# A change to a kernel

A Trainium2 kernel in raw Bass. Each change is traced through the code before it is run; then its result is given, and at the end why.

## The inputs

From the reference program:

~~~python
kernel_name = 'mk_cond_seq_d2_seqx_r8_6b625c'
~~~

The reference program's inputs, by name, type and shape:

~~~text
x: float32 [16, 128, 144]
cond_1152: float32 [16, 144]
L0_cond_Wq: float32 [144, 144]
L0_cond_Wk: float32 [144, 144]
L0_cond_Wv: float32 [144, 144]
L0_cond_Wp: float32 [144, 144]
L0_cond_bp: float32 [144]
L0_cond_W1: float32 [144, 576]
L0_cond_b1: float32 [576]
L0_cond_W2: float32 [576, 144]
L0_cond_b2: float32 [144]
L0_cond_Wa: float32 [144, 864]
L0_cond_ba: float32 [864]
L1_cond_W_qkv: float32 [144, 432]
L1_cond_b_qkv: float32 [432]
L1_cond_W_proj: float32 [144, 144]
L1_cond_b_proj: float32 [144]
L1_cond_W_fc1: float32 [144, 576]
L1_cond_b_fc1: float32 [576]
L1_cond_W_fc2: float32 [576, 144]
L1_cond_b_fc2: float32 [144]
L1_cond_W_ada: float32 [144, 864]
L1_cond_b_ada: float32 [864]
~~~

## The kernel

This version passes the check below. Parts that the changes do not touch are left out, as marked.

~~~python
from contextlib import ExitStack
import concourse.bass as bass
from concourse import mybir
F32 = mybir.dt.float32
F16 = mybir.dt.float16
BF16 = mybir.dt.bfloat16
ALU = mybir.AluOpType
ACT = mybir.ActivationFunctionType
AX_X = mybir.AxisListType.X
B, T, D = 16, 128, 144
H = 16
HD = D // H
FF = 4 * D
EPS = 1e-6
PAIRS = B // 4
TOK = 2 * T
NJ, NG = 4, 4
SLOT = 128 // NJ
PARTS = 3 * HD
MROW = PARTS
MS = 64.0
UNITS = 2 * NJ
NPROB = 4
CH = 4
KR = 109
CAT = CH * KR
QK, VC = 2 * NG * 128, D
WCOLS = QK + VC + FF
WS = 16.0
HALF = D // 2
FCH = (FF + 127) // 128
FLAST = FF - 128 * (FCH - 1)
MOD = 6 * D
MREP = 96
WAY = ([("norm_stats", 0, 0.0), ("norm_rows", 0, 2.0), ("norm_parts", 0, 3.0), ("turn_h", 0, 4.2), ("v", 0, 6.0)]
# ... lines 36 to 43 left out
       + [("turn_h", 1, 35.7)] + [("hidden", i, 37.5 + i) for i in range(3)]
       + [("mlp_out", 0, 41.0)])
SPAN = 45.0
LAG = 22.5
def first_row(stream, pair):
    return 2 * (PAIRS * stream + pair)
def at(pair, per_pair, k):
    return pair * per_pair + k
def wait(eng, sem, value):
    if not (isinstance(value, int) and value <= 0):
        eng.wait_ge(sem, value)
def two_layer_kernel(nc, x, c_rep, w_cat, w_proj, w_fc2, w_ada, wmask, qkmask, batch_sel, out):
    ctx = ExitStack()
    with ctx:
        def sb(name, shape, dt):
            return ctx.enter_context(nc.sbuf_tensor(name, shape, dt))
        def sem(name):
            return ctx.enter_context(nc.semaphore(name))
        def per_layer(make, name):
            return [make(f"{name}{l}") for l in range(2)]
        ident = sb("ident", [128, 128], F32)
        ident16 = sb("ident16", [128, 128], F16)
        identb = sb("identb", [128, 128], BF16)
        causal = sb("causal", [128, NG, 128], BF16)
        sel = sb("sel", [MREP, B, 128], BF16)
        selc = sb("selc", [MREP, B], F32)
        wmask_sb = sb("wmask_sb", [KR, CH], F32)
        qkmask_sb = sb("qkmask_sb", [128, 2], F32)
        c_sb = sb("c_sb", [HALF + 1, 2, MREP], F32)
        sc_sb = sb("sc_sb", [HALF + 1, 2, MREP], F32)
        w_raw = sb("w_raw", [KR, CH, WCOLS], F32)
        w_t = sb("w_t", [KR, WCOLS], F16)
        w16 = [sb(f"w16_{l}", [KR, CH, WCOLS], F16) for l in range(2)]
        wp_sb = [sb(f"wp_sb{l}", [HALF + 1, 2, D], F32) for l in range(2)]
        w2_sb = [sb(f"w2_sb{l}", [128, FCH, D], F32) for l in range(2)]
        wa_sb = [sb(f"wa_sb{l}", [HALF + 1, 2, MOD], F32) for l in range(2)]
        mod_f = [sb(f"mod_f{l}", [MREP, MOD], F32) for l in range(2)]
        mod_r = sb("mod_r", [MREP, MOD], F32)
        mod_b = [sb(f"mod_b{l}", [MREP, MOD], BF16) for l in range(2)]
        x_in = [sb(f"x_in{l}", [128, 2, D], F32) for l in range(2)]
        x_mid = [sb(f"x_mid{l}", [128, 2, D], F32) for l in range(2)]
        x_next = [sb(f"x_next{l}", [128, 2, D], F32) for l in range(2)]
        x_fin = [sb(f"x_fin{l}", [128, 2, D], F32) for l in range(2)]
# ... lines 87 to 99 left out
        qkT = [sb(f"qkT{l}", [128, 2 * NG, TOK], F16) for l in range(2)]
# ... lines 101 to 108 left out
        ffT = [sb(f"ffT{l}", [128, FCH, TOK], F32) for l in range(2)]
        ps = [ctx.enter_context(nc.psum_tensor(f"ps{l}", [128, 4, 512], F32)) for l in range(2)]
        const_in, sel_in, c_in = sem("const_in"), sem("sel_in"), sem("c_in")
        wraw_in = per_layer(sem, "wraw_in")
        wa_in, wp_in = per_layer(sem, "wa_in"), per_layer(sem, "wp_in")
        zeroed, ident_ok, consts_ok, ones_ok = sem("zeroed"), sem("ident_ok"), sem("consts_ok"), sem("ones_ok")
        sel_ok, silu_ok = sem("sel_ok"), sem("silu_ok")
        w_lo = per_layer(sem, "w_lo")
        w_ok = per_layer(sem, "w_ok")
        ada_ps, ada_sb = per_layer(sem, "ada_ps"), per_layer(sem, "ada_sb")
        ada_one, ada_split = per_layer(sem, "ada_one"), per_layer(sem, "ada_split")
        mod_ok = per_layer(sem, "mod_ok")
        x_loaded, y_stored = per_layer(sem, "x_loaded"), per_layer(sem, "y_stored")
        mod_ps = per_layer(sem, "mod_ps")
        st_done = per_layer(sem, "st_done")
        aggr_begun = per_layer(sem, "aggr_begun")
# ... lines 125 to 154 left out
        xmid_ok = per_layer(sem, "xmid_ok")
# ... lines 156 to 158 left out
        block = ctx.enter_context(nc.Block())
        lead = [(t + l * SPAN, 0, l, name, k) for l in range(2) for name, k, t in WAY]
        follow = [(t + LAG, 1, l, name, k) for t, _, l, name, k in lead]
        within = sorted(lead + [e for e in follow if e[0] < 2 * SPAN])
        over = sorted((t - 2 * SPAN, st, l, name, k) for t, st, l, name, k in follow if t >= 2 * SPAN)
        def turns(eng, step):
            for _, st, l, name, k in within:
                step(name, k, l, st, 0, l)
            with eng.Fori(1, PAIRS) as i:
                for t, st, l, name, k in sorted(within + [(t, 2, l, name, k) for t, _, l, name, k in over]):
                    if st == 2:
                        step(name, k, l, 1, i - 1, 2 * (i - 1) + l)
                    else:
                        step(name, k, l, st, i, 2 * i + l)
            for _, st, l, name, k in over:
                step(name, k, l, st, PAIRS - 1, 2 * (PAIRS - 1) + l)
        @block.sync
        def _(sp):
            sp.dma_start(c_sb[:, :, :], c_rep).then_inc(c_in, 16)
            sp.dma_start(wmask_sb[:, :], wmask).then_inc(const_in, 16)
            sp.dma_start(qkmask_sb[:, :], qkmask).then_inc(const_in, 16)
            sp.dma_start(selc[:, :], batch_sel).then_inc(sel_in, 16)
            for st in range(2):
                sp.sem_inc(y_stored[st], 16)
            for l in range(2):
                sp.dma_start(wa_sb[l][:, :, :], w_ada[l]).then_inc(wa_in[l], 16)
                if l == 1:
                    sp.wait_ge(w_ok[0], CH)
                sp.dma_start(w_raw[:, :, :], w_cat[l]).then_inc(wraw_in[l], 16)
                sp.dma_start(wp_sb[l][:, :, :], w_proj[l]).then_inc(wp_in[l], 16)
                sp.dma_start(w2_sb[l][:, :, :], w_fc2[l]).then_inc(wp_in[l], 16)
            def step(stage, k, layer, st, it, turn):
                if stage == "maxima":
                    b = k
                    sp.wait_ge(mT_sb[st], at(turn, 2, b + 1))
                    sp.dma_start(qkT[st][MROW:128:SLOT, 0:NG, b * T:(b + 1) * T],
                                 mrow[st][b][:, :, :]).then_inc(m_moved[st][b], 16)
                if stage == "mlp_out" and layer == 1:
                    sp.wait_ge(xout_ok[st], at(turn, 1, 1))
                    sp.dma_start(out[bass.ds(first_row(st, it), 2), :, :].rearrange("b t d -> t b d"),
                                 x_fin[st][:, :, :]).then_inc(y_stored[st], 16)
            turns(sp, step)
            for st in range(2):
                sp.wait_ge(y_stored[st], at(PAIRS, 16, 16))
        @block.gpsimd
        def _(pool):
            nc.gpsimd.memset(ident[:, :], 0.0).then_inc(zeroed, 1)
            nc.gpsimd.memset(causal[:, :, :], 0.0).then_inc(zeroed, 1)
            nc.gpsimd.memset(minus_half[:, :], -0.5).then_inc(zeroed, 1)
            nc.gpsimd.memset(eps_sb[:, :], EPS).then_inc(zeroed, 1)
            pool.wait_ge(zeroed, 4)
            nc.gpsimd.affine_select(out=ident[:, :], in_=ident[:, :], compare_op=ALU.not_equal, fill=1.0,
                                    base=0, pattern=[[-1, 128]], channel_multiplier=1).then_inc(ident_ok, 1)
            nc.gpsimd.affine_select(out=causal[:, :, :], in_=causal[:, :, :], compare_op=ALU.is_ge, fill=-1e30,
                                    base=0, pattern=[[0, NG], [-1, 128]], channel_multiplier=1).then_inc(ident_ok, 1)
            def step(stage, k, layer, st, it, turn):
                if stage == "norm_stats" and k == 0 and layer == 0:
                    wait(pool, xmid_ok[st], at(turn, 1, -1))
                    pool.dma_start(x_in[st][:, :, :],
                                   x[bass.ds(first_row(st, it), 2), :, :].rearrange("b t d -> t b d")
                                   ).then_inc(x_loaded[st], 16)
                if stage == "norm_stats":
                    n = k
                    pool.wait_ge(mv_done[st], at(turn, 4, 2 * n + 2))
                    nc.gpsimd.tensor_tensor(veps[st][:, :], mv[st][:, :, 1], eps_sb[:, :], ALU.add).then_inc(veps_done[st], 1)
                    pool.wait_ge(veps_done[st], at(turn, 2, n + 1))
                    nc.gpsimd.tensor_tensor(rstd[st][:, :], veps[st][:, :], minus_half[:, :], ALU.pow).then_inc(rstd_done[st], 1)
                if stage == "weight" and layer == 0:
                    pool.wait_ge(exp_ok[st], at(turn, UNITS, k + 1))
                    pool.sem_inc(cut_begun[st], 1)
                    p = probs[st][:, k % NPROB, :, :]
                    nc.gpsimd.affine_select(out=p, in_=p, compare_op=ALU.is_ge, fill=0.0, base=0,
                                            pattern=[[0, NG], [1, 128]],
                                            channel_multiplier=-1).then_inc(cut_ok[st], 1)
            turns(pool, step)
        @block.scalar
        def _(act):
            act.wait_ge(c_in, 16)
            act.wait_ge(ones_ok, 1)
            nc.scalar.activation(sc_sb[0:HALF, :, :], c_sb[0:HALF, :, :], ACT.Silu).then_inc(silu_ok, 1)
            act.wait_ge(ident_ok, 2)
            nc.scalar.copy(ident16[:, :], ident[:, :]).then_inc(consts_ok, 1)
            nc.scalar.copy(identb[:, :], ident[:, :]).then_inc(consts_ok, 1)
            act.wait_ge(const_in, 32)
            for l in range(2):
                act.wait_ge(ada_ps[l], 1)
                nc.scalar.copy(mod_f[l][:, :].rearrange("p (a n) -> p a n", a=2),
                               ps[l][0:MREP, 0:2, 0:MOD // 2]).then_inc(ada_sb[l], 1)
                act.wait_ge(wraw_in[l], 16)
                for k in range(CH):
                    if CH * l + k > 0:
                        act.wait_ge(w_ok[(CH * l + k - 1) // CH], (CH * l + k - 1) % CH + 1)
                    nc.scalar.activation(w_t[:, :], w_raw[:, k, :], ACT.Copy,
                                         scale=wmask_sb[:, k:k + 1]).then_inc(w_lo[l], 1)
            def step(stage, k, layer, st, it, turn):
                if stage == "turn_h":
                    n = k
                    bank = 2 if n == 0 else 0
                    act.wait_ge(hT_ps[st], at(turn, 2, n + 1))
                    if n == 0:
                        wait(act, f_ps[st], at(turn, 3, 0))
# ... lines 260 to 302 left out
                if stage == "hidden":
# ... lines 304 to 309 left out
                    else:
                        o = ffT[st][0:FLAST, FCH - 1, :]
                        i = ps[st][0:FLAST, 3, 0:TOK]
                    nc.scalar.activation(o, i, func, scale=1.0 / WS).then_inc(f_sb[st], 1)
            turns(act, step)
        @block.vector
        def _(dve):
            nc.vector.memset(sc_sb[:, :, :], 1.0).then_inc(ones_ok, 1)
            for l in range(2):
                nc.vector.memset(h_cat[l][:, :, 3 * D:CAT], 1.0).then_inc(ones_ok, 1)
                nc.vector.memset(v_aug[l][:, :, :, HD], 1.0).then_inc(ones_ok, 1)
                nc.vector.memset(o_nat[l][:, :, :, HALF], 1.0).then_inc(ones_ok, 1)
                nc.vector.memset(ffT[l][64:128, FCH - 1, :], 1.0).then_inc(ones_ok, 1)
            dve.wait_ge(sel_in, 16)
            nc.vector.tensor_copy(sel[:, :, :], selc[:, :].unsqueeze(2).broadcast_to([MREP, B, 128])).then_inc(sel_ok, 1)
            dve.wait_ge(const_in, 32)
            def modulation(l):
                f, r, p = mod_f[l], mod_r, mod_b[l]
                if l == 1:
                    dve.wait_ge(mod_ok[0], 1)
                dve.wait_ge(ada_sb[l], 1)
                scales = f[:, :].rearrange("p (a s n) -> p a s n", a=2, s=3)[:, :, 1, :]
                nc.vector.tensor_scalar(scales, scales, 1.0, None, ALU.add).then_inc(ada_one[l], 1)
                dve.wait_ge(ada_one[l], 1)
                nc.vector.tensor_copy(p[:, :], f[:, :]).then_inc(ada_split[l], 1)
                dve.wait_ge(ada_split[l], 1)
                for q in (32, 64):
                    nc.vector.tensor_tensor(r[q:q + 32, :], f[q:q + 32, :], p[q:q + 32, :],
                                            ALU.subtract).then_inc(ada_split[l], 1)
                dve.wait_ge(ada_split[l], 3)
                for q in (32, 64):
                    nc.vector.tensor_copy(p[q:q + 32, :], r[q:q + 32, :]).then_inc(ada_split[l], 1)
                dve.wait_ge(ada_split[l], 5)
                nc.vector.tensor_tensor(f[64:96, :], r[64:96, :], p[64:96, :],
                                        ALU.subtract).then_inc(ada_split[l], 1)
                dve.wait_ge(ada_split[l], 6)
                nc.vector.tensor_copy(p[64:96, :], f[64:96, :]).then_inc(mod_ok[l], 1)
            for l in range(2):
                modulation(l)
                for k in range(CH):
                    dve.wait_ge(w_lo[l], k + 1)
                    nc.vector.scalar_tensor_tensor(out=w16[l][:, k, :], in0=w_raw[:, k, :], scalar=WS,
                                                   in1=w_t[:, :], op0=ALU.mult, op1=ALU.subtract).then_inc(w_ok[l], 1)
            def norm_stats(st, turn, n, x_sb, mod_at):
                for b in range(2):
                    nc.vector.bn_stats(out=stats[st][:, b, :], in_=x_sb[:, b, :]).then_inc(st_done[st], 1)
                dve.wait_ge(st_done[st], at(turn, 4, 2 * n + 2))
                dve.sem_inc(aggr_begun[st], 1)
                for b in range(2):
                    nc.vector.bn_aggr(out=mv[st][:, b, :], in_=stats[st][:, b, :]).then_inc(mv_done[st], 1)
                dve.wait_ge(mv_done[st], at(turn, 4, 2 * n + 2))
                dve.wait_ge(mod_ps[st], at(turn, 2, n + 1))
                for b in range(2):
                    nc.vector.scalar_tensor_tensor(out=ln_t[st][:, b, :], in0=x_sb[:, b, :], scalar=mv[st][:, b, 0:1],
                                                   in1=mod_at(b)[:, D:2 * D], op0=ALU.subtract,
                                                   op1=ALU.mult).then_inc(t_done[st], 1)
# ... lines 366 to 380 left out
            def residual(st, turn, n, x_sb, x_out, done):
                nc.vector.tensor_copy(gated[st][:, :, :],
                                      ps[st][:, 1, 0:2 * D].rearrange("p (b d) -> p b d", b=2)).then_inc(gated_ok[st], 1)
                dve.wait_ge(gated_ok[st], at(turn, 4, 2 * n + 1))
                nc.vector.tensor_tensor(gated[st][:, :, :], ps[st][:, 0, 0:2 * D].rearrange("p (b d) -> p b d", b=2),
                                        gated[st][:, :, :], ALU.mult).then_inc(gated_ok[st], 1)
                dve.wait_ge(gated_ok[st], at(turn, 4, 2 * n + 2))
                nc.vector.tensor_tensor(x_out[:, :, :], x_sb[:, :, :], gated[st][:, :, :], ALU.add).then_inc(done, 1)
            def step(stage, k, layer, st, it, turn):
                x_sb = ((x_in, x_next)[layer], x_mid)[k % 2][st]
                first = 2 * k
                if stage == "norm_stats":
                    if k == 1:
                        dve.wait_ge(xmid_ok[st], at(turn, 1, 1))
                    elif layer == 0:
                        dve.wait_ge(x_loaded[st], at(it, 16, 16))
                    else:
                        dve.wait_ge(xout_ok[st], at(turn, 1, 0))
                    norm_stats(st, turn, k, x_sb, lambda b: ps[st][:, first + b, :])
                if stage == "norm_rows":
                    norm_rows(st, turn, k, lambda b: ps[st][:, first + b, :])
                if stage == "norm_parts":
                    norm_parts(st, turn, k)
                if stage == "qk":
                    dve.wait_ge(qk_hi[st], at(turn, 4, k + 1))
                    wait(dve, st_ps[st], at(turn, UNITS, 0))
                    nc.vector.scalar_tensor_tensor(
                        out=qkT[st][:, 2 * k:2 * k + 2, :].rearrange("p g t -> p (g t)"),
                        in0=ps[st][:, k, :], scalar=1.0 / WS, in1=qk_lo[st][:, k, :],
                        op0=ALU.mult, op1=ALU.subtract).then_inc(qk_ok[st], 1)
                if stage == "score":
                    b, j = k // NJ, k % NJ
                    dve.wait_ge(s_ps[st], at(turn, UNITS, k + 1))
                    nc.vector.tensor_reduce(mx[st][:, b, j, :], ps[st][:, k % 4, :].rearrange("p (g k) -> p g k", g=NG),
                                            AX_X, ALU.max).then_inc(mx_ok[st], 1)
                    if j == NJ - 1:
                        dve.wait_ge(mx_ok[st], at(turn, UNITS, k + 1))
                        wait(dve, mT_ps[st], at(turn, 2, 0))
                        nc.vector.tensor_scalar(mneg[st][:, b, :, :], mx[st][:, b, :, :].rearrange("p j g -> p g j"),
                                                -1.0 / MS, None, ALU.mult).then_inc(mneg_ok[st], 1)
                if stage == "by_query":
                    b = k
                    dve.wait_ge(on_ps[st], at(turn, 2, b + 1))
                    heads = ps[st][:, 3 - b, :].rearrange("p (h s) -> p h s", h=H)
                    nc.vector.reciprocal(out=rden[st][:, b, :], in_=heads[:, :, HD]).then_inc(rden_ok[st], 1)
                    dve.wait_ge(rden_ok[st], at(turn, 2, b + 1))
                    wait(dve, onT_ps[st], at(turn, 2, 0))
                    for c in range(2):
                        hs = slice(c * H // 2, (c + 1) * H // 2)
                        nc.vector.tensor_tensor(
                            o_nat[st][:, b, c, 0:HALF].rearrange("p (h d) -> p h d", d=HD), heads[:, hs, 0:HD],
                            rden[st][:, b, hs].unsqueeze(2).broadcast_to([128, H // 2, HD]),
                            ALU.mult).then_inc(on_ok[st], 1)
                if stage == "project":
                    dve.wait_ge(pj_ps[st], at(turn, 1, 1))
                    residual(st, turn, 0, (x_in, x_next)[layer][st], x_mid[st], xmid_ok[st])
                if stage == "mlp_out":
                    dve.wait_ge(y_ps[st], at(turn, 1, 1))
                    if layer == 0:
                        residual(st, turn, 1, x_mid[st], x_next[st], xout_ok[st])
                    else:
                        dve.wait_ge(y_stored[st], at(it, 16, 16))
                        residual(st, turn, 1, x_mid[st], x_fin[st], xout_ok[st])
            turns(dve, step)
        @block.tensor
        def _(pe):
            pe.wait_ge(silu_ok, 1)
            for l in range(2):
                pe.wait_ge(wa_in[l], 16)
                for n in range(2):
                    for c in range(2):
                        last = nc.tensor.matmul(ps[l][0:MREP, n, 0:MOD // 2], sc_sb[:, c, :],
                                                wa_sb[l][:, c, n * MOD // 2:(n + 1) * MOD // 2],
                                                start=(c == 0), stop=(c == 1))
                last.then_inc(ada_ps[l], 1)
            pe.wait_ge(sel_ok, 1)
            pe.wait_ge(consts_ok, 2)
            pe.wait_ge(ones_ok, 9)
            def modulation(layer, st, it, at_b, cols):
                for b in range(2):
                    n = cols.stop - cols.start
                    last = nc.tensor.matmul(at_b(b), sel[:, bass.ds(first_row(st, it) + b, 1), :].rearrange("p a t -> p (a t)"),
                                            mod_b[layer][:, cols], start=True, stop=True)
                return last
            def transpose_h(st, bank):
                dst = ps[st][0:KR, bank, :].bitcast(F16).rearrange("p (c t) -> p c t", c=CH)
                for b in range(2):
                    for c in range(CH):
                        last = nc.tensor.transpose(dst[:, c, b * T:(b + 1) * T],
                                                   h_cat[st][:, b, c * KR:(c + 1) * KR], ident16[:, :])
                return last
            def stacked(out, layer, st, cols):
                for c in range(CH):
                    last = nc.tensor.matmul(out, w16[layer][:, c, cols], hT[st][:, c, :], start=(c == 0), stop=(c == CH - 1))
                return last
# ... lines 476 to 491 left out
            def scores_by_key(st, u):
                b, r = u // NJ, SLOT * (u % NJ)
                ts = slice(b * T, (b + 1) * T)
                for g in range(NG):
                    last = nc.tensor.matmul(ps[st][:, u % 2, g * 128:(g + 1) * 128],
                                            qkT[st][r:r + PARTS + 1, NG + g, ts], qkT[st][r:r + PARTS + 1, g, ts],
                                            start=True, stop=True, skip_group_check=True)
                last.then_inc(st_ps[st], 1)
            def values(st, u):
                b, j = u // NJ, u % NJ
                for g in range(NG):
                    last = nc.tensor.matmul(ps[st][SLOT * j:SLOT * j + HD + 1, 2, g * 128:(g + 1) * 128],
                                            v_aug[st][:, b, NJ * g + j, :], probs[st][:, u % NPROB, g, :],
                                            start=True, stop=True, skip_group_check=True)
                last.then_inc(av_ps[st], 1)
# ... lines 507 to 520 left out
            def step(stage, k, layer, st, it, turn):
# ... lines 522 to 525 left out
                if stage == "turn_h":
                    pe.wait_ge(hcat_ok[st], at(turn, 2, k + 1))
                    transpose_h(st, 2 if k == 0 else 0).then_inc(hT_ps[st], 1)
                if stage == "v":
                    pe.wait_ge(hT_sb[st], at(turn, 2, 1))
                    pe.wait_ge(w_ok[layer], CH)
                    for b in range(2):
                        for c in range(CH):
                            last = nc.tensor.matmul(ps[st][:, 3, b * D:(b + 1) * D], hT[st][:, c, b * T:(b + 1) * T],
                                                    w16[layer][:, c, QK:QK + D], start=(c == 0), stop=(c == CH - 1))
                    last.then_inc(v_ps[st], 1)
                if stage == "qk":
                    if k == 3:
# ... lines 539 to 574 left out
                if stage == "project":
# ... lines 576 to 585 left out
                    modulation(layer, st, it, lambda b: ps[st][:, 2 + b, 0:2 * D],
                               slice(3 * D, 5 * D)).then_inc(mod_ps[st], 1)
                if stage == "hidden":
                    if k == 0:
                        pe.wait_ge(hT_sb[st], at(turn, 2, 2))
                    for m in range(2 * k, min(2 * k + 2, FCH)):
                        rows = 128 if m < FCH - 1 else FLAST
                        w0 = QK + D + 128 * m
                        last = stacked(ps[st][0:rows, 1 + k, (m % 2) * TOK:(m % 2 + 1) * TOK], layer, st,
                                       slice(w0, w0 + rows))
                    last.then_inc(f_ps[st], 1)
                if stage == "mlp_out":
                    pe.wait_ge(f_sb[st], at(turn, 3, 1))
                    modulation(layer, st, it, lambda b: ps[st][:, 1, b * D:(b + 1) * D], slice(5 * D, 6 * D))
                    pe.wait_ge(f_sb[st], at(turn, 3, 3))
                    for b in range(2):
                        for m in range(FCH):
                            rows = 128 if m < FCH - 1 else FLAST + 1
                            last = nc.tensor.matmul(ps[st][:, 0, b * D:(b + 1) * D], ffT[st][0:rows, m, b * T:(b + 1) * T],
                                                    w2_sb[layer][0:rows, m, :], start=(m == 0), stop=(m == FCH - 1))
                    last.then_inc(y_ps[st], 1)
            turns(pe, step)
def _layout(inputs):
    import numpy as np
    f = {k: np.asarray(v) for k, v in inputs.items()}
    def slots(w, third):
        w = w.reshape(-1, NG, NJ, HD)
        o = np.zeros((w.shape[0], NG, NJ, SLOT), w.dtype)
        for p in range(3):
            o[..., p * HD:(p + 1) * HD] = w
        o[..., MROW] = third
        return o.reshape(w.shape[0], -1)
    def cat(wq, wk, wv, w1, bq, bk, bv, b1):
        w = np.concatenate([slots(wq, 0), slots(wk, 0), wv, w1], axis=1)
        hi = np.concatenate([slots(bq[None], 0), slots(bk[None], MS), bv[None], b1[None]], axis=1)
        lo = np.concatenate([slots(bq[None], 0), slots(bk[None], MS), bv[None], b1[None]], axis=1)
        rows = np.concatenate([w, w, w, hi, lo, np.zeros((CAT - 3 * D - 2, WCOLS), w.dtype)], axis=0)
        return np.ascontiguousarray(rows.reshape(CH, KR, WCOLS).transpose(1, 0, 2))
    def halves(w, bias):
        o = np.zeros((HALF + 1, 2, w.shape[1]), w.dtype)
        o[:HALF] = w.reshape(2, HALF, -1).transpose(1, 0, 2)
        o[HALF, 0] = bias
        return o
    def hidden(w, bias):
        o = np.zeros((FCH * 128, w.shape[1]), w.dtype)
        o[:FF] = w
        o[FF] = bias
        return np.ascontiguousarray(o.reshape(FCH, 128, -1).transpose(1, 0, 2))
    z = np.zeros(D, np.float32)
    wq, wk, wv = np.split(f["L1_cond_W_qkv"], 3, axis=1)
    bq, bk, bv = np.split(f["L1_cond_b_qkv"], 3)
    a = {"x": f["x"]}
    a["w_cat0"] = cat(f["L0_cond_Wq"], f["L0_cond_Wk"], f["L0_cond_Wv"], f["L0_cond_W1"], z, z, z, f["L0_cond_b1"])
    a["w_cat1"] = cat(wq, wk, wv, f["L1_cond_W_fc1"], bq, bk, bv, f["L1_cond_b_fc1"])
    a["w_proj0"] = halves(f["L0_cond_Wp"], f["L0_cond_bp"])
    a["w_proj1"] = halves(f["L1_cond_W_proj"], f["L1_cond_b_proj"])
    a["w_fc2_0"] = hidden(f["L0_cond_W2"], f["L0_cond_b2"])
    a["w_fc2_1"] = hidden(f["L1_cond_W_fc2"], f["L1_cond_b_fc2"])
    a["w_ada0"] = halves(f["L0_cond_Wa"], f["L0_cond_ba"])
    a["w_ada1"] = halves(f["L1_cond_W_ada"], f["L1_cond_b_ada"])
    c = f["cond_1152"]
    c_rep = np.zeros((HALF + 1, 2, MREP), c.dtype)
    for p in range(3):
        c_rep[:HALF, :, 32 * p:32 * p + B] = c.T.reshape(2, HALF, B).transpose(1, 0, 2)
    a["c_rep"] = c_rep
    r = np.arange(CAT).reshape(CH, KR).T
    low = ((r >= D) & (r < 2 * D)) | (r == 3 * D + 1)
    a["wmask"] = np.ascontiguousarray(np.where(low, WS, 0.0).astype(np.float32))
    slot = np.arange(128) % SLOT
    q_low = (slot >= 2 * HD) & (slot < 3 * HD)
    k_low = (slot >= HD) & (slot < 2 * HD)
    a["qkmask"] = np.stack([np.where(q_low, 1 / WS, 0.0), np.where(k_low, 1 / WS, 0.0)], axis=1).astype(np.float32)
    a["batch_sel"] = (np.arange(MREP)[:, None] % 32 == np.arange(B)[None]).astype(np.float32)
    return a
def kernel(**inputs):
    import concourse.bacc as bacc
    import numpy as np
    from concourse.bass_utils import run_bass_kernel_spmd
    nc = bacc.Bacc("TRN2", target_bir_lowering=False, num_devices=1)
    arrays = _layout(inputs)
    ap = {n: nc.dram_tensor(n + "_dram", a.shape, mybir.dt.from_np(a.dtype), kind="ExternalInput").ap()
          for n, a in arrays.items()}
    out = nc.dram_tensor("out_dram", (B, T, D), F32, kind="ExternalOutput").ap()
    two_layer_kernel(nc, ap["x"], ap["c_rep"], [ap["w_cat0"], ap["w_cat1"]], [ap["w_proj0"], ap["w_proj1"]],
                     [ap["w_fc2_0"], ap["w_fc2_1"]], [ap["w_ada0"], ap["w_ada1"]], ap["wmask"], ap["qkmask"],
                     ap["batch_sel"], out)
    r = run_bass_kernel_spmd(nc, [{n + "_dram": a for n, a in arrays.items()}], core_ids=[0])
    return np.asarray(r.results[0]["out_dram"])
~~~

## The check

Each version is built for the chip and then run in the instruction-level simulator with its race detector on. The run must end, and the outputs must be finite and agree with the reference within bounds. A version can fail by a data race, a semaphore race, a deadlock, NaN or inf, wrong values, a read of memory that it has not written, or a refusal by the build. The simulator fills memory that was never written with NaN and refuses most reads of bytes that still belong to an earlier tile. The race detector takes semaphore waits and drains, with what follows from them, as order. Queue order serves between TensorE's matmuls and transposes, except in the row-tile case below; on another engine it does not order a compute instruction's write after an earlier compute instruction's read, whatever the distance. It also counts as data races, when nothing orders them, two engines on one PSUM bank and 32-partition quadrant, reads included; two matmuls from different row tiles of one tiling mode into one bank and quadrant; and two Pool instructions in which different Q7 cores both read or both write the same 16 partitions, the cores being counted from each operand's start partition. A wait on an engine's compute instruction covers its earlier compute instructions. Most reads of SBUF or PSUM bytes last written under another tensor's name are refused, padding included.

## Change 1, to the kernel above

~~~diff
--- before.py
+++ after.py
@@ -17,15 +17,17 @@
 NJ, NG = 4, 4
 SLOT = 128 // NJ
 PARTS = 3 * HD
-MROW = PARTS
+MROW = PARTS + 1
 MS = 64.0
 UNITS = 2 * NJ
 NPROB = 4
 CH = 4
 KR = 109
 CAT = CH * KR
-QK, VC = 2 * NG * 128, D
-WCOLS = QK + VC + FF
+QK = 2 * NG * 128
+WCOLS = QK + D + FF
+RAWCOLS = 3 * D + FF
+BIAS_ROW = (3 * D) % KR
 WS = 16.0
 HALF = D // 2
 FCH = (FF + 127) // 128
@@ -44,6 +46,8 @@
        + [("turn_h", 1, 35.7)] + [("hidden", i, 37.5 + i) for i in range(3)]
        + [("mlp_out", 0, 41.0)])
 SPAN = 45.0
+FIRST = ([("weights", 4 + i, 12.0 + 2.5 * i) for i in range(4)] + [("ada", 1, 8.0)]
+         + [("weights", 8 + i, 23.0 + 2.0 * i) for i in range(8)])
 LAG = 22.5
 def first_row(stream, pair):
     return 2 * (PAIRS * stream + pair)
@@ -52,7 +56,7 @@
 def wait(eng, sem, value):
     if not (isinstance(value, int) and value <= 0):
         eng.wait_ge(sem, value)
-def two_layer_kernel(nc, x, c_rep, w_cat, w_proj, w_fc2, w_ada, wmask, qkmask, batch_sel, out):
+def two_layer_kernel(nc, x, c_rep, w_cat, w_proj, w_fc2, w_ada, wmask, qkmask, batch_sel, k_const, out):
     ctx = ExitStack()
     with ctx:
         def sb(name, shape, dt):
@@ -65,22 +69,21 @@
         ident16 = sb("ident16", [128, 128], F16)
         identb = sb("identb", [128, 128], BF16)
         causal = sb("causal", [128, NG, 128], BF16)
-        sel = sb("sel", [MREP, B, 128], BF16)
+        sel = sb("sel", [MREP, B, 128], F16)
         selc = sb("selc", [MREP, B], F32)
         wmask_sb = sb("wmask_sb", [KR, CH], F32)
         qkmask_sb = sb("qkmask_sb", [128, 2], F32)
         c_sb = sb("c_sb", [HALF + 1, 2, MREP], F32)
         sc_sb = sb("sc_sb", [HALF + 1, 2, MREP], F32)
-        w_raw = sb("w_raw", [KR, CH, WCOLS], F32)
-        w_t = sb("w_t", [KR, WCOLS], F16)
+        w_raw = [sb(f"w_raw{l}", [KR, CH, RAWCOLS], F32) for l in range(2)]
+        w_t = sb("w_t", [KR, 2, FF], F16)
+        x_all = sb("x_all", [128, B, D], F32)
         w16 = [sb(f"w16_{l}", [KR, CH, WCOLS], F16) for l in range(2)]
         wp_sb = [sb(f"wp_sb{l}", [HALF + 1, 2, D], F32) for l in range(2)]
         w2_sb = [sb(f"w2_sb{l}", [128, FCH, D], F32) for l in range(2)]
         wa_sb = [sb(f"wa_sb{l}", [HALF + 1, 2, MOD], F32) for l in range(2)]
         mod_f = [sb(f"mod_f{l}", [MREP, MOD], F32) for l in range(2)]
-        mod_r = sb("mod_r", [MREP, MOD], F32)
-        mod_b = [sb(f"mod_b{l}", [MREP, MOD], BF16) for l in range(2)]
-        x_in = [sb(f"x_in{l}", [128, 2, D], F32) for l in range(2)]
+        mod_b = [sb(f"mod_b{l}", [MREP, MOD], F16) for l in range(2)]
         x_mid = [sb(f"x_mid{l}", [128, 2, D], F32) for l in range(2)]
         x_next = [sb(f"x_next{l}", [128, 2, D], F32) for l in range(2)]
         x_fin = [sb(f"x_fin{l}", [128, 2, D], F32) for l in range(2)]
@@ -109,16 +112,18 @@
         ffT = [sb(f"ffT{l}", [128, FCH, TOK], F32) for l in range(2)]
         ps = [ctx.enter_context(nc.psum_tensor(f"ps{l}", [128, 4, 512], F32)) for l in range(2)]
         const_in, sel_in, c_in = sem("const_in"), sem("sel_in"), sem("c_in")
-        wraw_in = per_layer(sem, "wraw_in")
+        wraw_in = [[sem(f"wraw_in{l}{p}") for p in range(2)] for l in range(2)]
+        kconst_in, spare_ok = sem("kconst_in"), sem("spare_ok")
+        x_in = [sem(f"x_in{n}") for n in range(2)]
         wa_in, wp_in = per_layer(sem, "wa_in"), per_layer(sem, "wp_in")
         zeroed, ident_ok, consts_ok, ones_ok = sem("zeroed"), sem("ident_ok"), sem("consts_ok"), sem("ones_ok")
         sel_ok, silu_ok = sem("sel_ok"), sem("silu_ok")
-        w_lo = per_layer(sem, "w_lo")
-        w_ok = per_layer(sem, "w_ok")
+        w_lo = sem("w_lo")
+        w_ok = sem("w_ok")
         ada_ps, ada_sb = per_layer(sem, "ada_ps"), per_layer(sem, "ada_sb")
         ada_one, ada_split = per_layer(sem, "ada_one"), per_layer(sem, "ada_split")
         mod_ok = per_layer(sem, "mod_ok")
-        x_loaded, y_stored = per_layer(sem, "x_loaded"), per_layer(sem, "y_stored")
+        y_stored = per_layer(sem, "y_stored")
         mod_ps = per_layer(sem, "mod_ps")
         st_done = per_layer(sem, "st_done")
         aggr_begun = per_layer(sem, "aggr_begun")
@@ -161,9 +166,12 @@
         follow = [(t + LAG, 1, l, name, k) for t, _, l, name, k in lead]
         within = sorted(lead + [e for e in follow if e[0] < 2 * SPAN])
         over = sorted((t - 2 * SPAN, st, l, name, k) for t, st, l, name, k in follow if t >= 2 * SPAN)
-        def turns(eng, step):
-            for _, st, l, name, k in within:
-                step(name, k, l, st, 0, l)
+        def turns(eng, step, first=lambda name, k: None):
+            for _, st, l, name, k in sorted(within + [(t, 2, 0, name, k) for name, k, t in FIRST]):
+                if st == 2:
+                    first(name, k)
+                else:
+                    step(name, k, l, st, 0, l)
             with eng.Fori(1, PAIRS) as i:
                 for t, st, l, name, k in sorted(within + [(t, 2, l, name, k) for t, _, l, name, k in over]):
                     if st == 2:
@@ -174,19 +182,29 @@
                 step(name, k, l, st, PAIRS - 1, 2 * (PAIRS - 1) + l)
         @block.sync
         def _(sp):
+            for st in range(2):
+                sp.sem_inc(y_stored[st], 16)
             sp.dma_start(c_sb[:, :, :], c_rep).then_inc(c_in, 16)
+            sp.dma_start(wa_sb[0][:, :, :], w_ada[0]).then_inc(wa_in[0], 16)
+            sp.dma_start(selc[:, :], batch_sel).then_inc(sel_in, 16)
             sp.dma_start(wmask_sb[:, :], wmask).then_inc(const_in, 16)
             sp.dma_start(qkmask_sb[:, :], qkmask).then_inc(const_in, 16)
-            sp.dma_start(selc[:, :], batch_sel).then_inc(sel_in, 16)
-            for st in range(2):
-                sp.sem_inc(y_stored[st], 16)
+            sp.dma_start(w_raw[0][:, :, 0:3 * D], w_cat[0][:, :, 0:3 * D]).then_inc(wraw_in[0][0], 16)
+            sp.dma_start(x_all[:, 0:2, :], x[0:2, :, :].rearrange("b t d -> t b d")).then_inc(x_in[0], 16)
+            sp.wait_ge(spare_ok, 2)
             for l in range(2):
-                sp.dma_start(wa_sb[l][:, :, :], w_ada[l]).then_inc(wa_in[l], 16)
-                if l == 1:
-                    sp.wait_ge(w_ok[0], CH)
-                sp.dma_start(w_raw[:, :, :], w_cat[l]).then_inc(wraw_in[l], 16)
-                sp.dma_start(wp_sb[l][:, :, :], w_proj[l]).then_inc(wp_in[l], 16)
-                sp.dma_start(w2_sb[l][:, :, :], w_fc2[l]).then_inc(wp_in[l], 16)
+                slots = w16[l][BIAS_ROW:BIAS_ROW + 1, CH - 1, QK // 2:QK].rearrange("p (h s) -> p h s", s=SLOT)
+                sp.dma_start(slots[:, :, MROW:MROW + 1], k_const,
+                             allow_slow_non_contiguous=True).then_inc(kconst_in, 16)
+            sp.dma_start(w_raw[0][:, :, 3 * D:RAWCOLS], w_cat[0][:, :, 3 * D:RAWCOLS]).then_inc(wraw_in[0][1], 16)
+            sp.dma_start(x_all[:, 2:B, :], x[2:B, :, :].rearrange("b t d -> t b d")).then_inc(x_in[1], 16)
+            sp.dma_start(wa_sb[1][:, :, :], w_ada[1]).then_inc(wa_in[1], 16)
+            sp.dma_start(wp_sb[0][:, :, :], w_proj[0]).then_inc(wp_in[0], 16)
+            sp.dma_start(w2_sb[0][:, :, :], w_fc2[0]).then_inc(wp_in[0], 16)
+            sp.dma_start(w_raw[1][:, :, 0:3 * D], w_cat[1][:, :, 0:3 * D]).then_inc(wraw_in[1][0], 16)
+            sp.dma_start(w_raw[1][:, :, 3 * D:RAWCOLS], w_cat[1][:, :, 3 * D:RAWCOLS]).then_inc(wraw_in[1][1], 16)
+            sp.dma_start(wp_sb[1][:, :, :], w_proj[1]).then_inc(wp_in[1], 16)
+            sp.dma_start(w2_sb[1][:, :, :], w_fc2[1]).then_inc(wp_in[1], 16)
             def step(stage, k, layer, st, it, turn):
                 if stage == "maxima":
                     b = k
@@ -206,17 +224,15 @@
             nc.gpsimd.memset(causal[:, :, :], 0.0).then_inc(zeroed, 1)
             nc.gpsimd.memset(minus_half[:, :], -0.5).then_inc(zeroed, 1)
             nc.gpsimd.memset(eps_sb[:, :], EPS).then_inc(zeroed, 1)
+            for l in range(2):
+                spare = w16[l][:, :, 0:QK].rearrange("p c (h s) -> p c h s", s=SLOT)[:, :, :, PARTS:SLOT]
+                nc.gpsimd.memset(spare, 0.0).then_inc(spare_ok, 1)
             pool.wait_ge(zeroed, 4)
             nc.gpsimd.affine_select(out=ident[:, :], in_=ident[:, :], compare_op=ALU.not_equal, fill=1.0,
                                     base=0, pattern=[[-1, 128]], channel_multiplier=1).then_inc(ident_ok, 1)
             nc.gpsimd.affine_select(out=causal[:, :, :], in_=causal[:, :, :], compare_op=ALU.is_ge, fill=-1e30,
                                     base=0, pattern=[[0, NG], [-1, 128]], channel_multiplier=1).then_inc(ident_ok, 1)
             def step(stage, k, layer, st, it, turn):
-                if stage == "norm_stats" and k == 0 and layer == 0:
-                    wait(pool, xmid_ok[st], at(turn, 1, -1))
-                    pool.dma_start(x_in[st][:, :, :],
-                                   x[bass.ds(first_row(st, it), 2), :, :].rearrange("b t d -> t b d")
-                                   ).then_inc(x_loaded[st], 16)
                 if stage == "norm_stats":
                     n = k
                     pool.wait_ge(mv_done[st], at(turn, 4, 2 * n + 2))
@@ -240,16 +256,21 @@
             nc.scalar.copy(ident16[:, :], ident[:, :]).then_inc(consts_ok, 1)
             nc.scalar.copy(identb[:, :], ident[:, :]).then_inc(consts_ok, 1)
             act.wait_ge(const_in, 32)
-            for l in range(2):
-                act.wait_ge(ada_ps[l], 1)
-                nc.scalar.copy(mod_f[l][:, :].rearrange("p (a n) -> p a n", a=2),
-                               ps[l][0:MREP, 0:2, 0:MOD // 2]).then_inc(ada_sb[l], 1)
-                act.wait_ge(wraw_in[l], 16)
-                for k in range(CH):
-                    if CH * l + k > 0:
-                        act.wait_ge(w_ok[(CH * l + k - 1) // CH], (CH * l + k - 1) % CH + 1)
-                    nc.scalar.activation(w_t[:, :], w_raw[:, k, :], ACT.Copy,
-                                         scale=wmask_sb[:, k:k + 1]).then_inc(w_lo[l], 1)
+            def first(name, k):
+                if name == "ada":
+                    act.wait_ge(ada_ps[k], 1)
+                    nc.scalar.copy(mod_f[k][:, :].rearrange("p (a n) -> p a n", a=2),
+                                   ps[k][0:MREP, 0:2, 0:MOD // 2]).then_inc(ada_sb[k], 1)
+                else:
+                    l, part, c = k // 8, k // 4 % 2, k % 4
+                    cols = slice(0, 3 * D) if part == 0 else slice(3 * D, RAWCOLS)
+                    act.wait_ge(wraw_in[l][part], 16)
+                    wait(act, w_ok, k - 1)
+                    nc.scalar.activation(w_t[:, k % 2, 0:cols.stop - cols.start], w_raw[l][:, c, cols], ACT.Copy,
+                                         scale=wmask_sb[:, c:c + 1]).then_inc(w_lo, 1)
+            for k in range(4):
+                first("weights", k)
+            first("ada", 0)
             def step(stage, k, layer, st, it, turn):
                 if stage == "turn_h":
                     n = k
@@ -311,7 +332,7 @@
                         o = ffT[st][0:FLAST, FCH - 1, :]
                         i = ps[st][0:FLAST, 3, 0:TOK]
                     nc.scalar.activation(o, i, func, scale=1.0 / WS).then_inc(f_sb[st], 1)
-            turns(act, step)
+            turns(act, step, first)
         @block.vector
         def _(dve):
             nc.vector.memset(sc_sb[:, :, :], 1.0).then_inc(ones_ok, 1)
@@ -323,33 +344,35 @@
             dve.wait_ge(sel_in, 16)
             nc.vector.tensor_copy(sel[:, :, :], selc[:, :].unsqueeze(2).broadcast_to([MREP, B, 128])).then_inc(sel_ok, 1)
             dve.wait_ge(const_in, 32)
-            def modulation(l):
-                f, r, p = mod_f[l], mod_r, mod_b[l]
-                if l == 1:
-                    dve.wait_ge(mod_ok[0], 1)
-                dve.wait_ge(ada_sb[l], 1)
-                scales = f[:, :].rearrange("p (a s n) -> p a s n", a=2, s=3)[:, :, 1, :]
-                nc.vector.tensor_scalar(scales, scales, 1.0, None, ALU.add).then_inc(ada_one[l], 1)
-                dve.wait_ge(ada_one[l], 1)
-                nc.vector.tensor_copy(p[:, :], f[:, :]).then_inc(ada_split[l], 1)
-                dve.wait_ge(ada_split[l], 1)
-                for q in (32, 64):
-                    nc.vector.tensor_tensor(r[q:q + 32, :], f[q:q + 32, :], p[q:q + 32, :],
-                                            ALU.subtract).then_inc(ada_split[l], 1)
-                dve.wait_ge(ada_split[l], 3)
-                for q in (32, 64):
-                    nc.vector.tensor_copy(p[q:q + 32, :], r[q:q + 32, :]).then_inc(ada_split[l], 1)
-                dve.wait_ge(ada_split[l], 5)
-                nc.vector.tensor_tensor(f[64:96, :], r[64:96, :], p[64:96, :],
-                                        ALU.subtract).then_inc(ada_split[l], 1)
-                dve.wait_ge(ada_split[l], 6)
-                nc.vector.tensor_copy(p[64:96, :], f[64:96, :]).then_inc(mod_ok[l], 1)
-            for l in range(2):
-                modulation(l)
-                for k in range(CH):
-                    dve.wait_ge(w_lo[l], k + 1)
-                    nc.vector.scalar_tensor_tensor(out=w16[l][:, k, :], in0=w_raw[:, k, :], scalar=WS,
-                                                   in1=w_t[:, :], op0=ALU.mult, op1=ALU.subtract).then_inc(w_ok[l], 1)
+            def first(name, k):
+                if name == "ada":
+                    f, p = mod_f[k], mod_b[k]
+                    dve.wait_ge(ada_sb[k], 1)
+                    scales = f[:, :].rearrange("p (a s n) -> p a s n", a=2, s=3)[:, :, 1, :]
+                    nc.vector.tensor_scalar(scales, scales, 1.0, None, ALU.add).then_inc(ada_one[k], 1)
+                    dve.wait_ge(ada_one[k], 1)
+                    nc.vector.tensor_copy(p[:, :], f[:, :]).then_inc(ada_split[k], 1)
+                    dve.wait_ge(ada_split[k], 1)
+                    nc.vector.tensor_tensor(p[32:64, :], f[32:64, :], p[32:64, :], ALU.subtract).then_inc(mod_ok[k], 1)
+                else:
+                    l, part, c = k // 8, k // 4 % 2, k % 4
+                    dve.wait_ge(w_lo, k + 1)
+                    t, raw = w_t[:, k % 2, :], w_raw[l][:, c, :]
+                    def parts(out, cols, of=lambda a: a):
+                        return nc.vector.scalar_tensor_tensor(
+                            out=out, in0=of(raw[:, cols]), scalar=WS,
+                            in1=of(t[:, cols] if part == 0 else t[:, 0:FF]), op0=ALU.mult, op1=ALU.subtract)
+                    if part == 0:
+                        slots = w16[l][:, c, 0:QK].rearrange("p (h s) -> p h s", s=SLOT)
+                        for r in range(3):
+                            parts(slots[:, :, r * HD:(r + 1) * HD], slice(0, 2 * D),
+                                  lambda a: a.rearrange("p (h d) -> p h d", d=HD))
+                        parts(w16[l][:, c, QK:QK + D], slice(2 * D, 3 * D)).then_inc(w_ok, 1)
+                    else:
+                        parts(w16[l][:, c, QK + D:WCOLS], slice(3 * D, RAWCOLS)).then_inc(w_ok, 1)
+            for k in range(4):
+                first("weights", k)
+            first("ada", 0)
             def norm_stats(st, turn, n, x_sb, mod_at):
                 for b in range(2):
                     nc.vector.bn_stats(out=stats[st][:, b, :], in_=x_sb[:, b, :]).then_inc(st_done[st], 1)
@@ -387,13 +410,16 @@
                 dve.wait_ge(gated_ok[st], at(turn, 4, 2 * n + 2))
                 nc.vector.tensor_tensor(x_out[:, :, :], x_sb[:, :, :], gated[st][:, :, :], ALU.add).then_inc(done, 1)
             def step(stage, k, layer, st, it, turn):
-                x_sb = ((x_in, x_next)[layer], x_mid)[k % 2][st]
+                b0 = first_row(st, it)
+                x_lay = x_next[st] if layer == 1 else x_all[:, bass.ds(b0, 2), :]
+                x_sb = x_mid[st] if k == 1 else x_lay
                 first = 2 * k
                 if stage == "norm_stats":
                     if k == 1:
                         dve.wait_ge(xmid_ok[st], at(turn, 1, 1))
                     elif layer == 0:
-                        dve.wait_ge(x_loaded[st], at(it, 16, 16))
+                        early = st == 0 and isinstance(it, int) and it == 0
+                        dve.wait_ge(x_in[0 if early else 1], 16)
                     else:
                         dve.wait_ge(xout_ok[st], at(turn, 1, 0))
                     norm_stats(st, turn, k, x_sb, lambda b: ps[st][:, first + b, :])
@@ -433,7 +459,7 @@
                             ALU.mult).then_inc(on_ok[st], 1)
                 if stage == "project":
                     dve.wait_ge(pj_ps[st], at(turn, 1, 1))
-                    residual(st, turn, 0, (x_in, x_next)[layer][st], x_mid[st], xmid_ok[st])
+                    residual(st, turn, 0, x_lay, x_mid[st], xmid_ok[st])
                 if stage == "mlp_out":
                     dve.wait_ge(y_ps[st], at(turn, 1, 1))
                     if layer == 0:
@@ -441,18 +467,20 @@
                     else:
                         dve.wait_ge(y_stored[st], at(it, 16, 16))
                         residual(st, turn, 1, x_mid[st], x_fin[st], xout_ok[st])
-            turns(dve, step)
+            turns(dve, step, first)
         @block.tensor
         def _(pe):
-            pe.wait_ge(silu_ok, 1)
-            for l in range(2):
-                pe.wait_ge(wa_in[l], 16)
-                for n in range(2):
-                    for c in range(2):
-                        last = nc.tensor.matmul(ps[l][0:MREP, n, 0:MOD // 2], sc_sb[:, c, :],
-                                                wa_sb[l][:, c, n * MOD // 2:(n + 1) * MOD // 2],
-                                                start=(c == 0), stop=(c == 1))
-                last.then_inc(ada_ps[l], 1)
+            def first(name, k):
+                if name == "ada":
+                    pe.wait_ge(silu_ok, 1)
+                    pe.wait_ge(wa_in[k], 16)
+                    for n in range(2):
+                        for c in range(2):
+                            last = nc.tensor.matmul(ps[k][0:MREP, n, 0:MOD // 2], sc_sb[:, c, :],
+                                                    wa_sb[k][:, c, n * MOD // 2:(n + 1) * MOD // 2],
+                                                    start=(c == 0), stop=(c == 1))
+                    last.then_inc(ada_ps[k], 1)
+            first("ada", 0)
             pe.wait_ge(sel_ok, 1)
             pe.wait_ge(consts_ok, 2)
             pe.wait_ge(ones_ok, 9)
@@ -494,7 +522,7 @@
                 ts = slice(b * T, (b + 1) * T)
                 for g in range(NG):
                     last = nc.tensor.matmul(ps[st][:, u % 2, g * 128:(g + 1) * 128],
-                                            qkT[st][r:r + PARTS + 1, NG + g, ts], qkT[st][r:r + PARTS + 1, g, ts],
+                                            qkT[st][r:r + MROW + 1, NG + g, ts], qkT[st][r:r + MROW + 1, g, ts],
                                             start=True, stop=True, skip_group_check=True)
                 last.then_inc(st_ps[st], 1)
             def values(st, u):
@@ -528,7 +556,8 @@
                     transpose_h(st, 2 if k == 0 else 0).then_inc(hT_ps[st], 1)
                 if stage == "v":
                     pe.wait_ge(hT_sb[st], at(turn, 2, 1))
-                    pe.wait_ge(w_ok[layer], CH)
+                    pe.wait_ge(kconst_in, 32)
+                    pe.wait_ge(w_ok, 8 * layer + 4)
                     for b in range(2):
                         for c in range(CH):
                             last = nc.tensor.matmul(ps[st][:, 3, b * D:(b + 1) * D], hT[st][:, c, b * T:(b + 1) * T],
@@ -588,6 +617,7 @@
                 if stage == "hidden":
                     if k == 0:
                         pe.wait_ge(hT_sb[st], at(turn, 2, 2))
+                        pe.wait_ge(w_ok, 8 * layer + 8)
                     for m in range(2 * k, min(2 * k + 2, FCH)):
                         rows = 128 if m < FCH - 1 else FLAST
                         w0 = QK + D + 128 * m
@@ -604,23 +634,13 @@
                             last = nc.tensor.matmul(ps[st][:, 0, b * D:(b + 1) * D], ffT[st][0:rows, m, b * T:(b + 1) * T],
                                                     w2_sb[layer][0:rows, m, :], start=(m == 0), stop=(m == FCH - 1))
                     last.then_inc(y_ps[st], 1)
-            turns(pe, step)
+            turns(pe, step, first)
 def _layout(inputs):
     import numpy as np
     f = {k: np.asarray(v) for k, v in inputs.items()}
-    def slots(w, third):
-        w = w.reshape(-1, NG, NJ, HD)
-        o = np.zeros((w.shape[0], NG, NJ, SLOT), w.dtype)
-        for p in range(3):
-            o[..., p * HD:(p + 1) * HD] = w
-        o[..., MROW] = third
-        return o.reshape(w.shape[0], -1)
-    def cat(wq, wk, wv, w1, bq, bk, bv, b1):
-        w = np.concatenate([slots(wq, 0), slots(wk, 0), wv, w1], axis=1)
-        hi = np.concatenate([slots(bq[None], 0), slots(bk[None], MS), bv[None], b1[None]], axis=1)
-        lo = np.concatenate([slots(bq[None], 0), slots(bk[None], MS), bv[None], b1[None]], axis=1)
-        rows = np.concatenate([w, w, w, hi, lo, np.zeros((CAT - 3 * D - 2, WCOLS), w.dtype)], axis=0)
-        return np.ascontiguousarray(rows.reshape(CH, KR, WCOLS).transpose(1, 0, 2))
+    def cat(w, bias):
+        rows = np.concatenate([w, w, w, bias[None], bias[None], np.zeros((CAT - 3 * D - 2, RAWCOLS), w.dtype)], axis=0)
+        return np.ascontiguousarray(rows.reshape(CH, KR, RAWCOLS).transpose(1, 0, 2))
     def halves(w, bias):
         o = np.zeros((HALF + 1, 2, w.shape[1]), w.dtype)
         o[:HALF] = w.reshape(2, HALF, -1).transpose(1, 0, 2)
@@ -631,12 +651,11 @@
         o[:FF] = w
         o[FF] = bias
         return np.ascontiguousarray(o.reshape(FCH, 128, -1).transpose(1, 0, 2))
-    z = np.zeros(D, np.float32)
-    wq, wk, wv = np.split(f["L1_cond_W_qkv"], 3, axis=1)
-    bq, bk, bv = np.split(f["L1_cond_b_qkv"], 3)
     a = {"x": f["x"]}
-    a["w_cat0"] = cat(f["L0_cond_Wq"], f["L0_cond_Wk"], f["L0_cond_Wv"], f["L0_cond_W1"], z, z, z, f["L0_cond_b1"])
-    a["w_cat1"] = cat(wq, wk, wv, f["L1_cond_W_fc1"], bq, bk, bv, f["L1_cond_b_fc1"])
+    w = np.concatenate([f["L0_cond_Wq"], f["L0_cond_Wk"], f["L0_cond_Wv"], f["L0_cond_W1"]], axis=1)
+    a["w_cat0"] = cat(w, np.concatenate([np.zeros(3 * D, w.dtype), f["L0_cond_b1"]]))
+    a["w_cat1"] = cat(np.concatenate([f["L1_cond_W_qkv"], f["L1_cond_W_fc1"]], axis=1),
+                      np.concatenate([f["L1_cond_b_qkv"], f["L1_cond_b_fc1"]]))
     a["w_proj0"] = halves(f["L0_cond_Wp"], f["L0_cond_bp"])
     a["w_proj1"] = halves(f["L1_cond_W_proj"], f["L1_cond_b_proj"])
     a["w_fc2_0"] = hidden(f["L0_cond_W2"], f["L0_cond_b2"])
@@ -645,7 +664,7 @@
     a["w_ada1"] = halves(f["L1_cond_W_ada"], f["L1_cond_b_ada"])
     c = f["cond_1152"]
     c_rep = np.zeros((HALF + 1, 2, MREP), c.dtype)
-    for p in range(3):
+    for p in range(2):
         c_rep[:HALF, :, 32 * p:32 * p + B] = c.T.reshape(2, HALF, B).transpose(1, 0, 2)
     a["c_rep"] = c_rep
     r = np.arange(CAT).reshape(CH, KR).T
@@ -655,7 +674,9 @@
     q_low = (slot >= 2 * HD) & (slot < 3 * HD)
     k_low = (slot >= HD) & (slot < 2 * HD)
     a["qkmask"] = np.stack([np.where(q_low, 1 / WS, 0.0), np.where(k_low, 1 / WS, 0.0)], axis=1).astype(np.float32)
-    a["batch_sel"] = (np.arange(MREP)[:, None] % 32 == np.arange(B)[None]).astype(np.float32)
+    a["batch_sel"] = ((np.arange(MREP)[:, None] % 32 == np.arange(B)[None])
+                      & (np.arange(MREP)[:, None] < 64)).astype(np.float32)
+    a["k_const"] = np.full((1, H, 1), MS * WS, np.float16)
     return a
 def kernel(**inputs):
     import concourse.bacc as bacc
@@ -668,6 +689,6 @@
     out = nc.dram_tensor("out_dram", (B, T, D), F32, kind="ExternalOutput").ap()
     two_layer_kernel(nc, ap["x"], ap["c_rep"], [ap["w_cat0"], ap["w_cat1"]], [ap["w_proj0"], ap["w_proj1"]],
                      [ap["w_fc2_0"], ap["w_fc2_1"]], [ap["w_ada0"], ap["w_ada1"]], ap["wmask"], ap["qkmask"],
-                     ap["batch_sel"], out)
+                     ap["batch_sel"], ap["k_const"], out)
     r = run_bass_kernel_spmd(nc, [{n + "_dram": a for n, a in arrays.items()}], core_ids=[0])
     return np.asarray(r.results[0]["out_dram"])
~~~

### Trace

1. Hunks in order.
- Constants: `MROW` 27→28, `RAWCOLS` 1008, `BIAS_ROW` 432 % 109 = 105, `WCOLS` stays 1744.
- `FIRST`: weights 4..7 at t=12..19.5, ada 1 at t=8, weights 8..15 at t=23..37; signature gains `k_const`.
- Buffers: two `w_raw` [109,4,1008], `w_t` [109,2,576], `x_all`; `sel`, `mod_b` F16; `mod_r`, `x_in` gone.
- Semaphores: `wraw_in[l][p]`, `kconst_in`, `spare_ok`, `x_in`, single `w_lo`, `w_ok`.
- `turns`: `first` merged into trip 0.
- SP: loads reordered, `k_const` DMA into `w16`.
- Pool: memsets of `w16` columns 27:32 per slot; x load removed.
- ACT, DVE: `first` converts weights and the modulation; DVE reads `x_all`.
- PE: ada 1 into `ps[1]` banks 0,1 at t=8; `scores_by_key` rows 29; new waits.
- Host: layout, `c_rep`, `batch_sel`, `k_const`.

2. Is `w_t` slot k%2 reused safely? ACT writes slot k%2 after `wait(act, w_ok, k - 1)`. k=0,1: no wait, fresh slots. k=2: `w_ok>=1`, the last DVE instruction of conversion 0, which covers its three earlier `parts`. k=9: `w_ok>=8`, conversion 7, slot 1. k=15: `w_ok>=14`, conversion 13, slot 1. DVE reads after `dve.wait_ge(w_lo, k + 1)`. Part 0 writes 0:432 and reads 0:288, 288:432; part 1 writes and reads 0:576. Both directions have their wait.

3. Who reads `w_raw[l]`? ACT after `act.wait_ge(wraw_in[l][part], 16)`, one DMA per semaphore; DVE inherits it through `w_lo`. Each layer has its own buffer, so the dropped `sp.wait_ge(w_ok[0], CH)` guarded an overwrite that no longer exists.

4. Is every column of `w16[l]` written before PE reads it? Per slot: 0:27 by DVE (32 slots × 9 columns, matching 288 = 32 × 9), 27:32 by the Pool memset, 1024:1168 and 1168:1744 by DVE. The DMA writes partition 105, chunk 3, slots 16..31, column 28, after `sp.wait_ge(spare_ok, 2)`. PE's `pe.wait_ge(kconst_in, 32)` is the full count of both DMAs, and carries the memsets with it. The F16 column 28 lies at byte 56 of a slot and column 26 at byte 52, so DVE and DMA touch disjoint bytes. Source and destination are both F16, no cast on SP. The descriptors number 16.

5. PE counts on `w_ok`. Layer 0 "v": 4 (k=0..3, all before `turns`); "hidden": 8; layer 1: 12 and 16. These match l = k//8, part = k//4%2. The first needs fall at t=6, 37.5, 51, 82.5; the producers stand at t<0, ≤19.5, ≤29, ≤37 in both ACT and DVE lists. No wait precedes its producer. "qk" must come after "v" to inherit these waits; its time is left out, the printed head of `WAY` ends with "v" at 6.0.

6. Does the constant keep its value? Before: `hi` and `lo` rows both held MS. Row 432 (not low): 16·64 − 0 = 1024. Row 433 (low): 1024 − f16(1024) = 0. Now: row 432 = chunk 3, partition 105 holds MS·WS = 1024, row 433 zero. Equal. `h_cat[..., 3 * D:CAT]` is 1.0, so k row 28 is 1024/16 = 64 after the "qk" `scalar_tensor_tensor`; `qkmask` is 0 at slot 28. Row 27 is zero in q and k, and adds 0 in `r:r + MROW + 1`. The DMA target `MROW:128:SLOT` becomes partitions 28, 60, 92, 124. 29 rows still fit a 32-row tile. The `scores` and `maxima` lines are left out.

7. Head order. Old `slots`: reshape (NG, NJ, HD), slot = 4g+j = head. New: `(h d)` with q heads 0..15, then k heads 0..15, into 32 slots. Same order; `L1_cond_W_qkv` is already q,k,v.

8. Modulation values. Rows 0:32 hold f16(f); rows 32:64 hold f − f16(f) by `tensor_tensor(p[32:64], f[32:64], p[32:64])`, both inputs starting at 32, one instruction in place, after `ada_split >= 1`. Two F16 parts give roughly 22 bits against three BF16 parts; the low part may be subnormal, a loss under 1e-4 absolute. Rows 64:96: silu(0)=0 plus bias, finite, multiplied by zero rows of `batch_sel`. `sel` and `mod_b` are both F16. All 96 rows are written by the copy.

9. Ada 1 in `ps[1]` banks 0,1 at t=8: does stream 1 collide? Stream 1 starts at t=22.5. Nothing used `ps[1]` earlier. PE's first stream-1 modulation writes banks 0,1 after ACT's copy must have finished. The PE "norm_stats" lines are left out. `mod_ok` is incremented and its only printed wait was DVE's; a PE wait on `mod_ok[layer]` at t=22.5 would cover `mod_ok[0]` only. Printed order that helps: ACT's copy at t=8 precedes its later increments on `w_lo` (k=4, t=12) and stream-0 stages. PE waits in stream-0 stages between 8 and 22.5 on ACT or DVE results (`qk_ok` follows `qk_hi`; DVE's ada 1 follows `ada_sb[1]`) cover the copy, since a wait covers the engine's earlier instructions. `scores` reads `qkT`, written by DVE at "qk"; any DVE increment after t=8 carries `ada_sb[1]`. The exact waits are not printed.

10. Ada 0: PE writes `ps[0]` banks 0,1; ACT copies after weights 0..3; DVE raises `mod_ok[0]`. PE's first modulation reads `mod_b[0]`, so it needs that count, which also covers the copy. Cycle? ACT weights 2 needs DVE 0, DVE 3 needs ACT 3, ACT ada needs PE's `ada_ps[0]`, which needs `silu_ok` and `wa_in[0]`. SP's `spare_ok` wait needs only Pool. PE at t=8 waits `wa_in[1]`, issued before SP's `turns`. The chain is acyclic.

11. `x_all`. Stream 0 trip 0 reads rows 0:2 after `x_in[0] >= 16`; stream 1 trip 0 reads rows 8:10, trip 1 stream 0 rows 2:4, last trip rows 6:8 and 14:16, after `x_in[1] >= 16`. `x_all` is never rewritten, so Pool's removed `xmid_ok` wait has nothing to guard. "project" reads follow the same engine's earlier wait. `x_lay` is built for every stage, with a register offset in the loop, on the free dimension; PE already addresses `sel` so, and the Trainium skill ("SBUF — State Buffer") speaks of register-held starts for engine operands, alignment here being 576-byte rows. Extra register use on DVE for each step is a residual build risk. `first = 2 * k` in `step` is local and leaves `turns(dve, step, first)` intact.

12. Space. Added: 32256 + 2304 + 9216 = 43776 bytes. Removed: 27904 + 3488 + 3456 + 2304 = 37152. Growth 6624; the total cannot be formed. Semaphores grow by two or three.

13. Pool neighbours. The memsets of `w16[0]` and `w16[1]` start at partition 0, 109 partitions, different tensors, same core per partition. Element count 4×32×5, three free dims. `zeroed >= 4` still counts four. The spare memsets start at byte 54 of a slot, element-aligned for F16.

14. Weighing. No printed line gives a certain fault. Possible ones, in order: a bank conflict on `ps[1]` between ACT's ada-1 copy and stream 1's first matmul; a builder refusal over the strided DMA or DVE registers; a leftover `PARTS + 1` in unseen lines. The riskiest is the first, expected to be ordered through `dve.wait_ge(ada_sb[k], 1)` and later DVE increments that PE awaits. The forecast is a pass.

Verdict before the run: it passes the check (chance of passing: 62 in 100).

### Result

The version passed the check.

## Why change 1 passed

A near version failed with a data race:

~~~text
RaceCondition: Single-core race (core 0)
WRITE(w16_0) without proper synchronization with prior op WRITE(w16_0) that updates kconst_in to 16, but this WRITE only waited on kconst_in >= 0. The prior op is SDMA packets on HWDGE queue of SP (qSPDynamicHW) engines 0,1,2,3,4,5,6,7,8,9,10,11,12,13,14,15 (#7 on engine 0).
The two writes touch different bytes of one aligned 4-byte SBUF block, which the hardware read-modify-writes as a unit.
[cut]
~~~

From that version to this one:

~~~diff
--- before.py
+++ after.py
@@ -18,5 +18,5 @@
 SLOT = 128 // NJ
 PARTS = 3 * HD
-MROW = PARTS
+MROW = PARTS + 1
 MS = 64.0
 UNITS = 2 * NJ
@@ -523,5 +523,5 @@
                 for g in range(NG):
                     last = nc.tensor.matmul(ps[st][:, u % 2, g * 128:(g + 1) * 128],
-                                            qkT[st][r:r + PARTS + 1, NG + g, ts], qkT[st][r:r + PARTS + 1, g, ts],
+                                            qkT[st][r:r + MROW + 1, NG + g, ts], qkT[st][r:r + MROW + 1, g, ts],
                                             start=True, stop=True, skip_group_check=True)
                 last.then_inc(st_ps[st], 1)
~~~

The tightest place is the `k_const` DMA. It writes `slots[:, :, MROW:MROW + 1]` of `w16[l]`, partition `BIAS_ROW` = 105, chunk 3, after `sp.wait_ge(spare_ok, 2)` only. DVE's `parts` writes F16 columns 0:27 of the same slots in conversion k=3 (k=11 for layer 1), and DVE has no wait on `kconst_in`. In layer 0 the two writes are unordered.

The deciding rule comes from the message: an engine's write and a DMA's write to different bytes of one aligned 4-byte SBUF block, without proper synchronization between them, count as a race. The Trainium skill's page "SBUF — State Buffer" gives element alignment for operands and does not state this rule; the effect on a chip is not run.

A slot is 32 × 2 = 64 bytes. With `MROW = PARTS`, column 27 takes bytes 54–55 and shares block 52–55 with column 26 (bytes 52–53). That fits the message: a write of `w16_0` that waited on `kconst_in >= 0`, against the SP DMA. The message does not name the second writer in the part printed; the code leaves one candidate, the third `parts` of conversion 3, columns 18:27, since the only other writer of that block is the Pool memset, which `spare_ok` puts before the DMA.

`MROW = PARTS + 1` moves the constant to bytes 56–57. Block 56–59 holds columns 28 and 29, written otherwise only by the Pool memset, which `spare_ok` orders. Block 52–55 is still shared by the memset's column 27 and DVE's column 26, but these are ordered: the memsets precede the Pool instructions that raise `ident_ok`, ACT waits for `ident_ok` at 2 before it raises `w_lo`, and DVE waits on `w_lo`. `r:r + MROW + 1` extends the contraction to 29 rows to reach row 28. In the original kernel DVE alone wrote `w16`.

The trace in hindsight. Step 4 decided it: bytes 52 and 56. Its reason, "disjoint bytes", is too weak: the near version's bytes were disjoint too. The closing fact is separate 4-byte blocks, 52–55 and 56–59. Step 14 ranked the `ps[1]` conflict first and missed this access.

In step 11, "PE already addresses `sel` so" and "576-byte rows" stand. Step 13 checked only element alignment for the memsets at byte 54 and missed that they share block 52–55 with DVE's column 26. Step 12, "Semaphores grow by two or three", is loose: added 2 + 2 + 2 = 6, removed 1 + 1 + 2 = 4, growth 2.

Steps 5, 6, 9 and 10 rested on left-out lines. The pass settles, for the check only, the `ps[1]` order, the `mod_ok` wait, DVE registers, the strided DMA and any leftover `PARTS + 1`.

To carry over. When a DMA writes 2-byte elements into an SBUF tensor whose neighbouring columns another engine writes with no semaphore between them, compute the aligned 4-byte block of each edge element; disjoint bytes inside one block are still reported as a race.
